# A change to a kernel

A Trainium2 kernel in Tile. Each change is traced through the code before it is run; then its result is given, and at the end why.

## The inputs

The reference program's inputs, by name, type and shape:

~~~text
x: float32 [2, 2048, 512]
cond_512: float32 [2, 256]
itok_BxS_0_999: int32 [2, 2048]
itok_BxS_0_4: int32 [2, 2048]
cond_64: float32 [2, 64]
fside_Bx32_0: float32 [2, 32]
mask_BxS_ik0: int32 [2, 2048]
L0_cond_weight: float32 [512, 512]
L0_cond_bias: float32 [512]
L0_cond_affine_w: float32 [512, 256]
L0_cond_affine_b: float32 [512]
L0_attn_alpha: float32 [1, 1, 512]
L0_attn_fc_w: float32 [512, 512]
L0_attn_fc_b: float32 [512]
L0_attn_fc_r_w: float32 [512, 512]
L0_attn_fc_r_b: float32 [512]
L0_attn_fc_i_w: float32 [512, 512]
L0_attn_fc_i_b: float32 [512]
L0_attn_fc_gate_w: float32 [512, 512]
L0_attn_fc_gate_b: float32 [512]
L0_attn_norm_w: float32 [512]
L0_attn_norm2_w: float32 [512]
L0_attn_mlp_gate_w: float32 [1536, 512]
L0_attn_mlp_gate_b: float32 [1536]
L0_attn_mlp_fc_w: float32 [1536, 512]
L0_attn_mlp_fc_b: float32 [1536]
L0_attn_out_w: float32 [512, 1536]
L0_attn_out_b: float32 [512]
L0_cond2_pw_g: float32 [500, 512]
L0_cond2_pw_b: float32 [500, 512]
L0_cond2_cp_g: float32 [5, 512]
L0_cond2_cp_b: float32 [5, 512]
L0_cond2_tm_g: float32 [5, 512]
L0_cond2_tm_b: float32 [5, 512]
L0_cond2_ms_g: float32 [3, 512]
L0_cond2_ms_b: float32 [3, 512]
L0_cond2_mem_W1: float32 [256, 512]
L0_cond2_mem_b1: float32 [512]
L0_cond2_mem_W2: float32 [512, 512]
L0_cond2_mem_b2: float32 [512]
L0_cond2_mem_g: float32 [512]
L0_cond2_mem_be: float32 [512]
L0_cond2_noi_W1: float32 [64, 512]
L0_cond2_noi_b1: float32 [512]
L0_cond2_noi_W2: float32 [512, 512]
L0_cond2_noi_b2: float32 [512]
L0_cond2_noi_g: float32 [512]
L0_cond2_noi_be: float32 [512]
L0_cond2_res_W1: float32 [32, 512]
L0_cond2_res_b1: float32 [512]
L0_cond2_res_W2: float32 [512, 512]
L0_cond2_res_b2: float32 [512]
L0_cond2_res_g: float32 [512]
L0_cond2_res_be: float32 [512]
L0_cond2_int_W1: float32 [3072, 512]
L0_cond2_int_b1: float32 [512]
L0_cond2_int_W2: float32 [512, 512]
L0_cond2_int_b2: float32 [512]
L0_cond2_int_g: float32 [512]
L0_cond2_int_be: float32 [512]
L0_cond2_aw: float32 [6]
L0_ffn_rhs: float32 [512, 512]
~~~

## The kernel

This version passes the check below. Parts that the changes do not touch are left out, as marked.

~~~python
from contextlib import ExitStack, nullcontext
import concourse.bass as bass
import concourse.tile as tile
from concourse import mybir
from concourse.bass import ts
from concourse.masks import make_identity
# ... lines 7 to 12 stand in the diff
PSUM = bass.MemoryType.PSUM
DRAM = bass.MemoryType.DRAM
P = 128
B, L, D, F = 2, 2048, 512, 1536
C = D // P
FC = F // P
T = 512
J = T // P
NB = B * L // T
PER_B = L // T
NT = B * L // P
S = 2 * T
NS = B * L // S
PER_S = L // S
G = 32
MAGIC = 12582912.0
_VECS = [
    ("L0_cond_bias", C), ("L0_cond_affine_b", C), ("L0_attn_alpha", C),
    ("L0_attn_norm_w", C), ("L0_attn_norm2_w", C),
    ("L0_attn_fc_b", C), ("L0_attn_fc_r_b", C), ("L0_attn_fc_i_b", C), ("L0_attn_fc_gate_b", C),
    ("L0_attn_mlp_gate_b", FC), ("L0_attn_mlp_fc_b", FC), ("L0_attn_out_b", C),
    ("L0_cond2_int_b1", C),
] + [(f"L0_cond2_{m}_{v}", C) for m in ("mem", "noi", "res") for v in ("b1", "b2", "g", "be")]
_COL = {}
_n = 0
for _name, _k in _VECS:
    _COL[_name] = _n
    _n += _k
_COL["cond_512"], _COL["cond_64"], _COL["fside"], _COL["aw"] = _n, _n + 4, _n + 6, _n + 8
NCOL = _n + 14
@with_exitstack
def adaln_attn_ffn(ctx: ExitStack, tc: tile.TileContext, a: dict, out: bass.AP):
    nc = tc.nc
    const = ctx.enter_context(tc.tile_pool(name="const", bufs=1))
    dram = ctx.enter_context(tc.tile_pool(name="dram", bufs=1, space=DRAM))
    small = ctx.enter_context(tc.tile_pool(name="small", bufs=2))
    def load_w(t, src):
        nc.sync.dma_start(t, src.rearrange("(c p) o -> p c o", p=P))
    cols = const.tile([P, NCOL], FP, name="cols")
    nc.sync.dma_start(cols, a["cols"])
    def col(name, k=0, n=1):
        at = _COL[name] + k
        return cols[:, at : at + n]
    scratch = [dram.tile([P, C, T], FP, tag=f"x2_{i}", name=f"x2_{i}") for i in range(NB)]
    y_d = [dram.tile([P, C, S], FP, tag=f"y_d{s}", name=f"y_d{s}") for s in range(NS)]
    hs_d = [dram.tile([P, C, S], FP, tag=f"hs_d{s}", name=f"hs_d{s}") for s in range(NS)]
    r_d = {
        (m, s): dram.tile([1, S], FP, tag=f"r{m}_d{s}", name=f"r{m}_d{s}")
        for m in (1, 2) for s in range(NS)
    }
    pp_d = [dram.tile([P, 4, FC // 2, T], FP, tag=f"pp_d{s}", name=f"pp_d{s}") for s in range(NS)]
    vs = [const.tile([P, C, B], FP, name=f"v_{m}") for m in range(3)]
    hv = const.tile([P, 3, C, B], FP, name="hv")
    styles = const.tile([P, C, B], FP, name="styles")
    dcoef = const.tile([P, C, B], FP, name="dcoef")
    kal = const.tile([P, C], FP, name="kal")
    wsm = const.tile([P, 6], FP, name="wsm")
    def refine(r, v, t):
        nc.vector.scalar_tensor_tensor(t, r, -0.5, v, ALU.mult, ALU.mult)
        nc.vector.tensor_mul(t, t, r)
        nc.vector.scalar_tensor_tensor(r, t, 1.5, r, ALU.add, ALU.mult)
    zones = {n: ctx.enter_context(tc.tile_pool(name=f"zone_{n}", bufs=1)) for n in "ABC"}
    ph1 = ctx.enter_context(ExitStack())
    wR = ph1.enter_context(tc.tile_pool(name="wR", bufs=4, side="right", reuse_waits="tile"))
    act = ph1.enter_context(ExitStack())
    mm_ps = act.enter_context(tc.tile_pool(name="mm_ps", bufs=8, space=PSUM))
    held = {}
    def mm(name):
        return mm_ps.tile([P, T], FP, tag="mm", name=name)
    def weight(name, zone=None):
        return (zones[zone] if zone else wR).tile([P, 7, 2, 2 * P], FP, tag="w", name=name)
    def part(w, *shape):
        n, m = shape
        return w.rearrange("p a b c -> p (a b c)")[:, : n * m].rearrange("p (n m) -> p n m", m=m)
    def combine(w):
        nc.gpsimd.tensor_add(w[:, 4], w[:, 2], w[:, 3])
        nc.gpsimd.tensor_sub(w[:, 5], w[:, 4], w[:, 0])
        nc.gpsimd.tensor_sub(w[:, 2], w[:, 0], w[:, 2])
        nc.gpsimd.tensor_sub(w[:, 6], w[:, 1], w[:, 5])
    def by_chunks(w):
        return w.rearrange("(c p) o -> p c o", p=P)
    def product(ps, ws, slot, xs, u, first, last):
        n = 2 * len(ws)
        for k in range(n):
            ins = nc.tensor.matmul(
                ps, ws[k // 2][:, slot, k % 2, ts(u, P)], xs[k],
                start=(first and k == 0), stop=(last and k == n - 1), skip_group_check=True,
            )
        return ins
    def paired(ws, xs, name, tap, out11, out12, out21, out22, at=()):
        U = (0, 1)
        def step(n, ps, slot, first, last, f):
            for u in U:
                product(ps[u], ws, slot, xs(n - 1), u, first, last)
# ... lines 107 to 110 left out
        k1, k2, k3 = {}, {}, {}
        def kept(k, n):
            def f(u):
                k[u] = tap(u, pa[u], n)
            return f
        def of_22(u):
            k3[u] = tap(u, pa[u], 3)
            out22(u, pd[u], k3[u])
        pa = [mm(f"{name}_a{u}") for u in U]
        step(1, pa, 0, True, False, kept(k1, 1))
        pb = [mm(f"{name}_b{u}") for u in U]
        step(2, pb, 1, True, True, lambda u: out11(u, pb[u], k1[u]))
        step(3, pa, 5, False, False, kept(k2, 2))
        pd = [mm(f"{name}_d{u}") for u in U]
# ... lines 125 to 128 left out
    def paired_in_place(ws, B11, B21, B12, B22, banks, tap, out11, out12, out21, out22,
                        then=(), added=None, shared=False, late=None):
        U = (0, 1)
        def step(ps, slot, X, first, last):
            X = [x[:, k, :] for x in X for k in range(x.shape[1])]
            if late and step.n < 2:
                n = len(ws) // 2
                for h in (0, 1):
                    for u in U:
                        ins = product(
                            ps[u], ws[n * h : n * h + n], slot, X[2 * n * h : 2 * n * h + 2 * n], u,
                            first and not h and not (u and shared), last and h,
                        )
                        if (step.n, u, h) in then:
                            then[step.n, u, h]()
                mids.append(ins)
            else:
                for u in U:
                    ins = held["ins"] = product(
                        ps[u], ws, slot, X, u, first and not (u and shared), last
                    )
                    if not u:
                        mids.append(ins)
                    if (step.n, u) in then:
                        then[step.n, u]()
            ends.append(ins)
            if step.n in then:
                then[step.n]()
# ... lines 157 to 194 left out
        if shared:
            less = tap(5, k2, kd)
            pe = banks("e")
            step(pe, 2, B12, True, True)
            k3 = tap(3, pe, less)
        else:
            step(pa, 2, B12, False, False)
            k3 = tap(3, pa, kd)
        more(3, pd)
        out22(pd, k3)
# ... lines 205 to 213 left out
    def operand_sums(Bt, name):
        t1, t2, t4 = (
            actp.tile([P, 2, T], FP, tag=f"T{k}", name=f"{name}_{k}", bufs=1) for k in (1, 2, 4)
# ... lines 217 to 231 left out
    def keep(u, ps, n):
        t = tp.tile([P, T], FP, tag="k", name=f"k{n}")
        nc.scalar.copy(t, ps)
# ... lines 235 to 238 left out
    def load_x(s):
        b, t0 = divmod(s, PER_S)
        t = halves(f"x_{s}")
        nc.sync.dma_start(t, by_chunks(a["xT"][b])[:, :, ts(t0, S)])
# ... lines 243 to 262 left out
    identb = const.tile([P, P], BF, name="identb")
# ... lines 264 to 266 left out
    def constants():
        groups = ident.rearrange("p (j r) -> p j r", r=G)
        nc.vector.memset(epsc, 1e-6)
        nc.vector.tensor_copy(identb, ident)
# ... lines 271 to 273 left out
    def rows_of(name, parts, t):
        ps = mm(f"{name}_r")
        for n, (v, w) in enumerate(parts):
            nc.tensor.matmul(ps[G * n : G * n + G], v, w, start=True, stop=True)
        nc.scalar.copy(t, ps)
    def columns_of(name, t, sel):
        n = sel.shape[1]
        ps = mm(f"{name}_c")[:, : C * n].rearrange("p (c n) -> p c n", n=n)
        for o in range(C):
            nc.tensor.matmul(ps[:, o, :], t[:, ts(o, P)], sel, start=True, stop=True)
        return ps
    idle = mm("idle")
    def busy(n):
        for _ in range(n):
            nc.tensor.matmul(idle[:, 0:P], ones, ones, start=True, stop=True)
    def styles_of():
        ps = mm("ps_styles")
        for o in range(C):
            for j in range(2):
                nc.tensor.matmul(
                    ps[:, o * B : o * B + B], affT[:, j, ts(o, P)], col("cond_512", j * B, B),
# ... lines 295 to 317 left out
        ps = columns_of("ps_dcoef", t, summing[:, 0:B])
# ... lines 319 to 372 left out
    def inv_rms(tot, m, s):
        n = S // 4
        held = {}
        def total():
            ps = held["ps"] = mm(f"rms{m}_{s}_ps")[:, :n]
            for j in range(4):
                nc.tensor.matmul(
                    ps[32 * j : 32 * j + 32], ones[:, 0:32], tot[0][:, ts(j, n)],
                    start=True, stop=True,
                )
        def log():
            t = row(f"rms{m}_{s}")
# ... lines 385 to 392 left out
            nc.vector.scalar_tensor_tensor(q, held["ps"], D * 1e-6, q, ALU.add, ALU.mult)
            nc.vector.tensor_scalar(q, q, -0.5 / D, 1.5, ALU.mult, ALU.add)
            nc.vector.tensor_mul(r, r, q)
        def store():
            r = held["r"]
            queue = nc.sync if (m, s) == (2, NS - 1) else nc.scalar
            for j in range(4):
                queue.dma_start(r_d[m, s][:, ts(j, n)], r[32 * j : 32 * j + 1])
        return total, log, exp, step, store
    def normed_halves(m, s, src, weight):
        Bt = halves(f"h{m}_{s}")
        nc.sync.dma_start(Bt, src)
        r = row(f"r{m}_{s}")
# ... lines 406 to 429 left out
    def cond(s):
# ... lines 431 to 457 left out
        def of(o):
            if o not in y:
                y[o] = row(f"y_{s}_{o}")
# ... lines 461 to 480 left out
            def f(u, ps, kept):
                nc.vector.scalar_tensor_tensor(
                    of(u + o)[:, half], ps, dcoef[:, u + o, b : b + 1], kept, ALU.mult, ALU.add
                )
                if o == 0 and half is b_:
                    clip(u)
# ... lines 487 to 512 left out
    def load_rec(o, behind):
        w = weight(f"w_rec_{o}", "C" if o == C - 1 else None)
        nc.vector.tensor_copy(w[0:1, 0:4, 0, 0:2 * P:P], behind)
        for u, (n1, n2) in enumerate((("w_r", "w_i"), ("w_fc", "w_g"))):
            for k, n in ((0, n1), (2, n2)):
                nc.sync.dma_start(
                    w[:, k : k + 2, :, ts(u, P)],
                    a[n].rearrange("(h c p) o -> p h c o", h=2, p=P)[:, :, :, ts(o, P)],
# ... lines 521 to 523 left out
    def links(s, o, r, i, f, g, last, new, tots):
        y = row(f"yr_{s}_{o}")
# ... lines 526 to 535 left out
        def scan():
            nc.vector.tensor_mul(i, f, i)
            nc.vector.tensor_tensor_scan(
                f, r, i, 0.0 if s % PER_S == 0 else last[:, o : o + 1], ALU.mult, ALU.add
# ... lines 540 to 561 left out
    def recur(s, last):
        new = small.tile([P, C], FP, tag="carry", name=f"carry_{s}")
        tots = []
        for o in range(C):
            r, i, f, g = (row(f"{n}_{s}_{o}") for n in "rifg")
# ... lines 567 to 575 left out
            def out21(u, ps):
                nc.scalar.copy((i, g)[u][:, a_], ps)
# ... lines 578 to 596 left out
            paired([w_rec[o]], xs, f"rec_{s}_{o}", keep, out1(a_), out1(b_), out21, out22, at)
            chain.clear()
            chain.update(links(s, o, r, i, f, g, last, new, tots))
        return new
    w_up = [None] * (FC // 2)
    def load_up(p, behind):
        w = weight(f"w_up_{p}", {1: "A", 2: "B", 5: "C"}.get(p))
        nc.vector.tensor_copy(w[0:1, 0:4, 0, 0:2 * P:P], behind)
        for u in range(2):
            for k, n in ((0, "w_mg"), (2, "w_mf")):
                nc.sync.dma_start(
                    w[:, k : k + 2, :, ts(u, P)],
                    a[n].rearrange("(h c p) f -> p h c f", h=2, p=P)[
                        :, :, :, ts(p + u * (FC // 2), P)
# ... lines 611 to 614 left out
    def up(s, xs, parts, at):
        for p in parts:
            fs = (p, p + FC // 2)
            gate = [row(f"gate_{s}_{f}") for f in fs]
            prod = [row(f"prod_{s}_{f}") for f in fs]
# ... lines 620 to 643 left out
            paired(
                [w_up[p]], xs, f"up_{s}_{p}", keep, out1(a_), out1(b_), out21, out22,
# ... lines 646 to 649 left out
    def load_dn(g):
        w = weight(f"w_dn_{g}")
        src = a["w_mo"].rearrange("(h c p) o -> p h c o", h=2, p=P)[:, :, 2 * g : 2 * g + 2, :]
        for k, o in ((0, 0), (2, D // 2)):
            for h in range(2):
                nc.sync.dma_start(w[:, k + h], src[:, h, :, o : o + D // 2])
# ... lines 656 to 686 left out
    rq = w3.tile([P, C, D], BF, name="rq", bufs=1)
# ... lines 688 to 691 left out
    onehot = w3.tile([P, NT, R], BF, name="onehot", bufs=1)
    tables = w3.tile([P, 4, D], BF, name="tables", bufs=1)
# ... lines 694 to 709 left out
    def down(s, then=()):
# ... lines 711 to 715 left out
        for o in range(C):
            t = dp.tile([P, S], FP, tag="res", name=f"res_{s}_{o}", bufs=4)
            nc.sync.dma_start(t, hs_d[s][:, o, :])
            for k, half in enumerate((a_, b_)):
                x = xr[2 * (o % 2) + k]
                nc.sync.dma_start(x, by_chunks(a["xT"][b])[:, o, ts(2 * t0 + k, T)])
# ... lines 722 to 725 left out
        def pair(f):
            return lambda *x: [f(u, *(y[u] if y is not None else None for y in x)) for u in (0, 1)]
        def tap(n, ps, less):
            kept = []
            for u in (0, 1):
                t = tmp(f"dk{n}")
                if n == 4:
                    held["dk"] = nc.scalar.copy(t, ps[u])
                else:
                    o, half = {1: (u, a_), 2: (u, b_), 3: (u + 2, b_)}[n]
                    if less:
                        nc.vector.tensor_sub(less[u], res[o][:, half], less[u])
                        nc.vector.tensor_add(t, ps[u], less[u])
# ... lines 739 to 745 left out
        return paired_in_place(
            w_dn, [b11], [b21], [b12], [b22],
            lambda n: [
                (d_ps if n == "d" else ab_ps).tile([P, T], FP, tag="s", name=f"dn_{s}_{n}{u}")
                for u in (0, 1)
            ], tap,
            pair(lambda u, ps, kept: store(u, a_, ps, kept)),
            pair(lambda u, ps, kept: store(u, b_, ps, kept)),
            pair(lambda u, ps: store(u + 2, a_, ps, res[u + 2][:, a_])),
            pair(lambda u, ps, kept: store(u + 2, b_, ps, kept)), then,
        )
    def mm(name):
# ... lines 758 to 776 left out
        ps = columns_of("ps_sh", held["w1"][:, C, :], apart.rearrange("p m b -> p (m b)"))
# ... lines 778 to 783 left out
    def over_channels(t, name):
        ps = mm(f"{name}_ps")
# ... lines 786 to 804 left out
        ps = columns_of(f"ps_sv_{m}", held[m][:, C, :], summing[:, 0:B])
# ... lines 806 to 838 left out
    def rhs_scales():
# ... lines 840 to 846 left out
        for n in range(C):
            nc.vector.tensor_scalar(
                rT[:, C, ts(n, P)], ones, s[:, 1, n : n + 1], None, ALU.mult
# ... lines 850 to 855 left out
    def rhs_rows():
        pb = mm("ps_rsbc")
        for n in range(C):
            nc.tensor.transpose(pb[:, ts(n, P)], held["rT"][:, C, ts(n, P)], ident)
        nc.vector.tensor_copy(rsbc, pb)
    def rhs_part(n):
        pt = mm(f"ps_rq_{n}")
        for c in range(C):
            nc.tensor.transpose(pt[:, ts(c, P)], held["rT"][:, n, ts(c, P)], ident)
        nc.vector.tensor_scalar(
            rq[:, :, ts(n, P)], pt.rearrange("p (c q) -> p c q", q=P), -127.0, None, ALU.max
        )
    def one_hots():
# ... lines 869 to 879 left out
        for k, (lo, hi) in enumerate(((0, 5), (5, 8), (8, 10))):
            shape = [P, NT, hi - lo]
            nc.vector.tensor_tensor(
                onehot[:, :, lo:hi], ids[:, k, :].unsqueeze(2).to_broadcast(shape),
                row_of[:, lo:hi].unsqueeze(1).to_broadcast(shape), ALU.is_equal,
            )
    TABLES = (("tm", 0, 5, R), ("ms", 5, 3, R + 5), ("cp", 0, 5, R + 8))
    gains_d = [
        dram.tile([len(TERMS) * m, D], BF, tag=f"gains_{n}", name=f"gains_{n}")
        for n, _, m, _ in TABLES
    ]
    def load_classes():
        t = held["cls"] = w14("classes")
        nc.vector.memset(betas_flat, 0.0)
        for k, (n, lo, m, _) in enumerate(TABLES):
            nc.sync.dma_start(t[0:m, k, :], a[n][:, 0:D])
            nc.sync.dma_start(t[0:m, 3 + k, :], a[n][:, D : 2 * D])
    def class_gains(k):
        m = TABLES[k][2]
        t = held["cls"][:m]
        for part in range(3):
            h = t[:, 6, :].bitcast(BF)[:, ts(part % 2, D)]
# ... lines 902 to 904 left out
            for q, (_, of) in enumerate(TERMS):
# ... lines 906 to 910 left out
    def class_biases():
        ps = mm("ps_betas")
        for k, (n, lo, m, means) in enumerate(TABLES):
            for at in (k, 3 + k):
                t = held["cls"][:, at, :]
                for c in range(C):
                    p = ps[:, (at * C + c) * 8 : (at * C + c) * 8 + m]
                    nc.tensor.transpose(p, t[0:m, ts(c, P)], ident[0:m, 0:m])
# ... lines 919 to 962 left out
    def scaled(k, rhs, behind=None):
        for c in range(C):
            if behind is None:
                nc.vector.tensor_scalar(rhs(c), rhs(c), wsm[:, k : k + 1], None, ALU.mult)
            else:
                with tc.issue_after(behind.ins):
                    nc.scalar.activation(rhs(c), rhs(c), AF.Identity, scale=wsm[:, k : k + 1])
    def vectors(of):
        ps = mm("ps_vec")
# ... lines 972 to 983 left out
    def quarters(first, second, behind=None):
        ws = [w3.tile([P, 7, 2, 2 * P], FP, tag="w", name=f"w_int_{first}_{g}") for g in (0, 1)]
        views = []
        for at, k in enumerate((first, second)):
            for g in (0, 1):
                for h in (0, 1):
                    nc.sync.dma_start(
                        ws[g][:, 2 * h + at],
                        block_of(k)[:, 2 * g : 2 * g + 2, ts(h, 2 * P)],
                    )
            views.append(lambda c, at=at: ws[c // 2][:, at : at + 3 : 2, c % 2, :])
            scaled(k, views[-1], behind)
# ... lines 996 to 1014 left out
    def second_weight():
        ws, _ = quarters(5, 0, held["dk"])
# ... lines 1017 to 1028 left out
    m2_ps = banks(ctx, "m2_ps", 4)
# ... lines 1030 to 1034 left out
    def place(name, *shape, dtype=FP):
        if name not in places:
            n = 1
            for k in shape:
                n *= k
            places[name] = io.tile([P, n], FP if dtype == FP else BF, name=name)
        t = places[name]
        if dtype != FP and t.dtype == FP:
            t = t.bitcast(dtype)
        if len(shape) == 2:
            return t.rearrange("p (a b) -> p a b", b=shape[1])
        return t
    carve(weight("zone_A", "A"), ("x2T0", 8), ("o4_0", 4), ("q0", 2))
    carve(weight("zone_C", "C"), ("x2n0", 8), ("o4_1", 4), ("z1T", 2))
    carve(weight("zone_B", "B"), ("pw0", 8), ("k0", 2), ("k1", 2), ("k2", 2))
    rows = place("rows", 3, D)
# ... lines 1051 to 1053 left out
    w2 = place("int_w2", C, D)
    load_w(w2, a["int_W2"])
    for name, n in (("qT0", 2), ("pw1", 8), ("mT", 8), ("q1", 2)):
        place(name, n * 256)
    PAIRS = (0, 1)
    def duo(t, q):
        return t[:, 2 * q : 2 * q + 2]
    turn = [0]
    def tr(name, dtype=FP):
        turn[0] ^= 1
        return tr_ps[turn[0]].tile([P, 2, D], dtype, tag="tr", name=name)
    def stats(mv, j, t, name):
        st = small.tile([P, 6], FP, tag="st", name=f"{name}_st_{j}", bufs=4)
        nc.vector.bn_stats(st, t)
        held["stats"] = nc.vector.bn_aggr(mv[:, j, :], st)
    def rstd_of(mv, name):
        n = mv.shape[1]
        r = small.tile([P, J], FP, tag="rstd", name=f"{name}_rstd", bufs=4)[:, :n]
        v = small.tile([P, 2, J], FP, tag="rv", name=f"{name}_rv", bufs=4)[:, :, :n]
        nc.vector.tensor_scalar(v[:, 0, :], mv[:, :, 1], 1e-5, None, ALU.add)
        held["root"] = nc.scalar.activation(r, v[:, 0, :], AF.Sqrt)
        nc.vector.reciprocal(r, r)
        refine(r, v[:, 0, :], v[:, 1, :])
        return r
    def normed(out_, in_, mv, r, j):
        return nc.vector.tensor_scalar(
            out_, in_, mv[:, j, 0:1], r[:, j : j + 1], ALU.subtract, ALU.mult
        )
    def to_channels(dst, q, src, name):
        pt = tr(name)
        for j in (0, 1):
            for c in range(C):
                nc.tensor.transpose(
                    pt[:, j, ts(c, P)], src[:, j, ts(c, P)], ident
                )
        nc.scalar.copy(
            dst[:, :, ts(q, 2 * P)].rearrange("p c (j t) -> p j c t", j=2),
            pt.rearrange("p j (c t) -> p j c t", t=P),
        )
    def block(tag, i=None):
        return place(tag if i is None else f"{tag}{i % 2}", C, T)
    def load(i):
        x2T = block("x2T", i)
        nc.sync.dma_start(x2T, scratch[i])
        return {"x2T": x2T}
    def gather(t, g):
        nc.gpsimd.indirect_dma_start(
            out=g, out_offset=None, in_=a["pw"],
            in_offset=bass.IndirectOffsetOnAxis(ap=idx_pw[:, t : t + 1], axis=0),
        )
    def as_rows(r, mv, name):
        v = small.tile([P, 2, J], FP, tag="fold", name=f"{name}_v", bufs=2)
        rows = small.tile([P, 2, J, len(TERMS)], BF, tag="rows", name=f"{name}_rows", bufs=4)
        nc.vector.tensor_copy(v[:, 0, :], r)
        nc.vector.scalar_tensor_tensor(v[:, 1, :], mv[:, :, 0], -1.0, r, ALU.mult, ALU.mult)
        at = 0
        for n in (3, 2, 1):
            nc.vector.tensor_copy(
                rows[:, :, :, at : at + n], v.unsqueeze(3).to_broadcast([P, 2, J, n])
            )
            if n > 1:
                nc.vector.tensor_sub(v, v, rows[:, :, :, at])
            at += n
        return rows
    NQ = len(TERMS)
    def by_tiles(name, i):
        z = place(name, 2, D, dtype=BF).rearrange("p a (j t) -> p a j t", t=P)
        if not i:
            nc.gpsimd.memset(z, 0.0)
        return z
    def spread(dst, i, of, rows):
        n = of.stop - of.start
        oh = onehot[:, i * J : i * J + J, of]
        return nc.vector.tensor_mul(
            dst, oh.unsqueeze(2).to_broadcast([P, J, NQ, n]),
            rows.unsqueeze(3).to_broadcast([P, J, NQ, n]),
        )
    def spread_in_groups(dst, i, of, rows):
        n = of.stop - of.start
        groups = dst.rearrange("p j (g x) -> p j g x", x=G)[:, :, :, : NQ * n]
        ins = spread(groups[:, :, 0, :].rearrange("p j (q n) -> p j q n", n=n), i, of, rows)
        nc.scalar.copy(
            groups[:, :, 1:4, :], groups[:, :, 0:1, :].to_broadcast([P, J, 3, NQ * n])
        )
        return ins
    def to_rows(dst, src):
        nc.sync.dma_start(
            dst.rearrange("p a (j t) -> p (a j) t", t=P),
            src.rearrange("p a j t -> p (a j t)"), transpose=True,
        )
    def norm_by_tokens(i, k, behind=()):
        def queued(n):
            return tc.issue_after(behind[n].ins) if behind else nullcontext()
        x2n = k["x2n"] = place(f"x2n{i % 2}", J, D)
        mv = small.tile([P, J, 2], FP, tag="mv", name=f"mv1_{i}", bufs=4)
        for q in PAIRS:
            if behind:
                turn[0] = 1
            with queued(q):
                pt = tr(f"tr_x_{i}_{q}")
                for j in (0, 1):
                    for c in range(C):
                        nc.tensor.transpose(
                            pt[:, j, ts(c, P)], k["x2T"][:, c, ts(2 * q + j, P)], ident
                        )
            nc.scalar.copy(duo(x2n, q), pt)
            for j in (2 * q, 2 * q + 1):
                stats(mv, j, x2n[:, j, :], f"s1_{i}")
        r = rstd_of(mv, f"r1_{i}")
        z1 = by_tiles("q0", i)
        rows = as_rows(r, mv, f"w1_{i}")
        spread_in_groups(z1[:, 0], i, slice(0, 5), rows[:, 0])
        ins = spread_in_groups(z1[:, 1], i, slice(5, 8), rows[:, 0])
        k["z1T"] = place("z1T", 2, T, dtype=BF)
        to_rows(k["z1T"], z1)
        k["ln"] = [place(f"o4_{q}", 2, D) for q in PAIRS]
        with tc.issue_after(ins.ins):
            for j in range(J):
                normed(k["ln"][j // 2][:, j % 2, :], x2n[:, j, :], mv, r, j)
        k["rows"] = rows
    def branch_by_tokens(i, k):
        ln = k["ln"]
        z2 = by_tiles("q1", i)
        of_means = z2[:, 1, :, 3 * R : NR].rearrange("p j (q r) -> p j q r", r=RB - R)
        nc.scalar.copy(
            z2[:, 1, :, 0 : 3 * R].rearrange("p j (n r) -> p j n r", r=R),
            onehot[:, i * J : i * J + J, :].unsqueeze(2).to_broadcast([P, J, 3, R]),
        )
        h0 = k["h0"] = []
        mv2 = small.tile([P, J, 2], FP, tag="mv", name=f"mv2_{i}", bufs=4)
        def pair_stats(q):
            for j in (0, 1):
                stats(mv2, 2 * q + j, h0[q][:, j, :], f"s2_{i}")
        for q in PAIRS:
            pw = place(f"pw{q}", 2, 2 * D)
# ... lines 1189 to 1198 stand in the diff
        rows = k["rows"]
        pair_stats(1)
        spread(of_means[:, :, :, 0:8], i, slice(0, 8), rows[:, 1])
        r = rstd_of(mv2, f"r2_{i}")
        rows = as_rows(r, mv2, f"w2_{i}")
        spread_in_groups(z2[:, 0], i, slice(0, 5), rows[:, 0])
        last = spread(of_means[:, :, :, 8:], i, slice(0, 5), rows[:, 1])
        k["z2T"] = place(f"z2T{i % 2}", 2, T, dtype=BF)
        if i:
            to_rows(k["z2T"], z2)
        else:
            k["z2"] = z2
            to_rows(k["z2T"][:, 1:2], z2[:, 1:2])
        return last
    def rows_of_first():
        pt = m2_ps.tile([P, D], BF, tag="mm", name="tr_z2")
        for j in range(J):
            nc.tensor.transpose(pt[:, ts(j, P)], k["z2"][:, 0, j, :], identb)
        nc.scalar.copy(k["z2T"][:, 0, :], pt)
    def by_tokens(i, k):
        norm_by_tokens(i, k)
# ... lines 1220 to 1226 stand in the diff
        z = k["z2T"][:, 0] if n == 2 else k["z1T"][:, n]
        rows = NQ * TABLES[n][2]
        ps = [tr(f"gain_{i}_{n}_{q}") for q in parts]
        for at, q in enumerate(parts):
            for c in (2 * q, 2 * q + 1):
                of = slice(G * c, G * c + rows)
                nc.tensor.matmul(
                    ps[at][:, c % 2, :], tables[of, n, ts(c, P)], z[of], start=True, stop=True
                )
        for at, q in enumerate(parts):
            held["gained"] = nc.vector.tensor_mul(duo(dst, q), ps[at], duo(src, q))
    h1s, o4s, mvs = {}, {}, {}
    H = T // 2
    def up(i, k, then):
        h1 = h1s[i] = block("h1")
        h_a, h_b = slice(0, H), slice(H, T)
        first, second = (k["x2T"], block("mT")), (block("tT"), block("hT", i))
        def banks(n):
            return m2_ps.tile([P, 2, H], FP, tag="mm", name=f"ps_h1_{i}_{n}").rearrange(
                "p u t -> u p t"
            )
        def both(ps):
            return ps.rearrange("u p t -> p u t")
# ... lines 1250 to 1256 stand in the diff
                nc.scalar.copy(t, both(ps))
            return t
        def silu(o, half, src):
            nc.scalar.activation(
                h1[:, o, half], src, AF.Silu, bias=col("L0_cond2_int_b1", o)
            )
        def added(n, ps):
            o, half = {1: (0, h_a), 2: (0, h_b), 3: (2, h_b), 4: (2, h_a)}[n]
            for u in (0, 1):
                nc.tensor.matmul(
                    ps[u], tables[:NR, 3, ts(o + u, P)], k["z2T"][:NR, 1, half],
                    start=False, stop=(n != 2), skip_group_check=True,
                )
        def out11(ps, kept):
            nc.vector.tensor_add(h1[:, 0:2, h_a], both(ps), kept)
        def out12(ps, kept):
            nc.vector.tensor_add(h1[:, 0:2, h_b], both(ps), kept)
            for o in (0, 1):
                silu(o, slice(0, T), h1[:, o, :])
        def out22(ps, kept):
            nc.vector.tensor_add(h1[:, 2:4, h_b], both(ps), kept)
            for o in (2, 3):
                silu(o, h_b, h1[:, o, h_b])
        def out21(ps, kept):
            nc.vector.tensor_add(h1[:, 2:4, h_a], both(ps), kept)
            for o in (2, 3):
                silu(o, h_a, h1[:, o, h_a])
        paired_in_place(
            w_int, *([t[:, :, h] for t in q] for h in (h_a, h_b) for q in (first, second)),
            banks, tap, out11, out12, out21, out22, then, added, True, None if i else behind_branch,
        )
    def down2(i, nxt):
        h1 = h1s.pop(i)
        o4 = o4s[i] = [place(f"o4_{q}", 2, D) for q in PAIRS]
        mv = mvs[i] = small.tile([P, J, 2], FP, tag="mv", name=f"mv3_{i}", bufs=4)
        for q in (1, 0):
            for j in (2 * q, 2 * q + 1):
                if nxt and j in (2, 3, 0):
                    gains(i + 1, nxt, (2, 3, 0).index(j))
                ps = m2_ps.tile([P, D], FP, tag="mm", name=f"ps_o_{i}_{j}")
                for c in range(C):
                    nc.tensor.matmul(
                        ps, h1[:, c, ts(j, P)], w2[:, c, :], start=(c == 0), stop=(c == C - 1)
                    )
                t = o4[q][:, j % 2, :]
                nc.vector.tensor_add(t, ps, b2_bc)
                stats(mv, j, t, f"s3_{i}")
    def gained(out_, in_, mean, r):
        nc.vector.scalar_tensor_tensor(out_, in_, mean, g_bc, ALU.subtract, ALU.mult)
        nc.vector.scalar_tensor_tensor(out_, out_, r, be_bc, ALU.mult, ALU.add)
    def largest(out_, t):
        nc.vector.tensor_reduce(out_, t, AX.X, ALU.max, apply_absolute_value=True)
    def shifted(t, inv):
        nc.vector.tensor_scalar(t, t, inv, MAGIC, ALU.mult, ALU.add)
    def rounded(qn, t):
        nc.vector.tensor_scalar(qn, t, -MAGIC, 127.0, ALU.add, ALU.min)
    def by_rhs(t, qT, scale, name):
        ps = m2_ps.tile([P, D], FP, tag="mm", name=name)
        for c in range(C):
            nc.tensor.matmul(
                ps, qT[:, ts(c, P)], rq[:, c, :], start=(c == 0), stop=(c == C - 1)
            )
        nc.vector.scalar_tensor_tensor(t, ps, scale, rsbc, ALU.mult, ALU.mult)
    out_t = out.rearrange("(n p) d -> p n d", p=P)
    def last_norm(i):
        o4, mv = o4s[i], mvs[i]
        r = rstd_of(mv, f"r3_{i}")
        qs = small.tile([P, 3, J], FP, tag="qs", name=f"qs_{i}")
        for q in PAIRS:
            for j in (0, 1):
                t, at = o4[q][:, j, :], 2 * q + j
                gained(t, t, mv[:, at, 0:1], r[:, at : at + 1])
            largest(qs[:, 0, 2 * q : 2 * q + 2], o4[q])
        quant_scale(qs[:, 1, :], qs[:, 2, :], qs[:, 0, :])
        return qs
    def int8_values(i, qs, q):
        t = o4s[i][q]
        for j in (0, 1):
            at = 2 * q + j
            shifted(t[:, j, :], qs[:, 2, at : at + 1])
        qn = place(f"q{q}", 2, D, dtype=BF)
        rounded(qn, t)
        nc.vector.tensor_scalar(qn, qn, -127.0, None, ALU.max)
        nc.sync.dma_start(
            place(f"qT{q}", 2, D, dtype=BF).rearrange("p j (c t) -> p (j c) t", t=P),
            qn.rearrange("p j d -> p (j d)"), transpose=True,
        )
    def int8_product(i, qs, x2n, q, behind):
        t, qT = o4s[i][q], place(f"qT{q}", 2, D, dtype=BF)
        for j in (0, 1):
            at = 2 * q + j
            with tc.issue_after(behind.ins):
                by_rhs(t[:, j, :], qT[:, j, :], qs[:, 1, at : at + 1], f"ps_f_{i}_{q}_{j}")
        nc.vector.tensor_add(t, t, duo(x2n, q))
        nc.sync.dma_start(out_t[:, i * J + 2 * q : i * J + 2 * q + 2], t)
    def part_norm(i, j):
        h1 = h1s[i]
        ps = m2_ps.tile([P, D], FP, tag="mm", name=f"ps_o_{i}_{j}")
        nc.tensor.matmul(ps, ones[0:1, :], b2_bc[0:1, :], start=True, stop=False)
        for c in range(C):
            nc.tensor.matmul(ps, h1[:, c, ts(j, P)], w2[:, c, :], start=False, stop=(c == C - 1))
        mv = small.tile([P, J, 2], FP, tag="mv", name=f"mv3_{i}_{j}", bufs=4)[:, 0:1]
        stats(mv, 0, ps, f"s3_{i}_{j}")
        r = rstd_of(mv, f"r3_{i}_{j}")
        t = place(f"o4_{j // 2}", 2, D)[:, j % 2, :]
        gained(t, ps, mv[:, 0, 0:1], r[:, 0:1])
        qs = small.tile([P, 3, J], FP, tag="qs4", name=f"qs_{i}_{j}", bufs=4)[:, :, 0:1]
        largest(qs[:, 0, :], t)
        quant_scale(qs[:, 1, :], qs[:, 2, :], qs[:, 0, :])
        shifted(t, qs[:, 2, :])
        qn = places["pw0"].bitcast(BF)[:, ts(j, D)]
        rounded(qn, t)
        return t, qs, qn
    def part_product(i, j, t, qs, qn):
        pt = tr(f"trq_{i}_{j}", BF)[:, 0, :]
        for c in range(C):
            nc.tensor.transpose(pt[:, ts(c, P)], qn[:, ts(c, P)], identb)
        qT = places["pw1"].bitcast(BF)[:, ts(j, D)]
        nc.vector.tensor_scalar(qT, pt, -127.0, None, ALU.max)
        by_rhs(t, qT, qs[:, 1, :], f"ps_f_{i}_{j}")
        nc.vector.tensor_add(t, t, place(f"x2n{i % 2}", J, D)[:, j, :])
        nc.sync.dma_start(out_t[:, i * J + j], t)
    with tc.high_priority():
# ... lines 1380 to 1385 stand in the diff
    gains(0, k, 1)
    pb = m2_ps.tile([P, D], FP, tag="mm", name="ps_bias")
    def beta(m, c):
        return betas_flat[:, (m * C + c) * RB : (m * C + c) * RB + G]
    for m, at, slots in ((0, 0, slice(1, 4, 2)), (2, 2, slice(1, 4, 2)), (1, 2, None), (3, 2, 2)):
        for c in range(C):
            w = w_int[at + c // 2]
            if slots is None:
                w = w[:, 0:1, c % 2, :].to_broadcast([P, 2, 2 * P])
            else:
                w = w[:, slots, c % 2, :]
            nc.tensor.matmul(
                pb[G * c : G * c + G, 2 * P if m == 3 else 0 :], beta(m, c), w,
                start=(m == 0), stop=(m == 3), skip_group_check=True,
            )
    nc.vector.tensor_add(bias, pb, bias)
    def class_bias():
        ps = m2_ps.tile([P, D], FP, tag="mm", name="ps_bias_sum")[:RB]
        nc.tensor.matmul(ps, summing[:, 0:RB], bias, start=True, stop=True)
        tab = place("q0", 2, D, dtype=BF)
        t = bias[:RB]
        for part in range(3):
            h = tab[:RB, part % 2, :]
            nc.scalar.copy(h, t if part else ps)
            if part < 2:
                with tc.issue_after(branch_rows.ins):
                    nc.vector.tensor_sub(t, t if part else ps, h)
            nc.sync.dma_start(tables[part * R : part * R + R, 3, :], h[0:R])
            for q, (_, of) in enumerate(TERMS):
                if of == part:
                    at = 3 * R + q * (RB - R)
                    nc.sync.dma_start(tables[at : at + RB - R, 3, :], h[R:RB])
    def times():
        with tc.issue_after(branch_rows.ins):
            gains(0, k, 0)
    def behind_branch(n):
        return tc.issue_after(held["gained"].ins if n else held["root"].ins)
    in_first = {
        (0, 1, 0): steps(class_bias, lambda: branch_by_channels(0, k)),
        (0, 0, 1): times,
        (0, 1, 1): rows_of_first,
# ... lines 1427 to 1435 stand in the diff
        then = {} if last else in_first
        if last:
            qs = []
            then[0] = lambda: qs.append(last_norm(i - 1))
            then[1] = lambda: [int8_values(i - 1, qs[0], q) for q in PAIRS]
            then[2] = lambda: int8_product(i - 1, qs[0], last["x2n"], 0, held["ins"])
# ... lines 1442 to 1448 stand in the diff
            def half():
                for j in (2, 3):
                    parts[j] = part_norm(i, j)
            then[6, 0] = half
        up(i, k, then)
        if nxt:
            down2(i, nxt)
        else:
            for j in (0, 1):
                parts[j] = part_norm(i, j)
            for j in (2, 3, 0, 1):
                part_product(i, j, *parts[j])
        last, k = k, nxt
def _arrays(i):
    import numpy as np
    def cat(*names):
        return np.concatenate([i[n] for n in names], axis=1)
    cols = np.zeros((P, NCOL), np.float32)
    for name, k in _VECS:
        cols[:, _COL[name] : _COL[name] + k] = i[name].reshape(k, P).T
    c512 = i["cond_512"].reshape(B, 2, P).transpose(2, 1, 0).reshape(P, 2 * B)
    cols[:, _COL["cond_512"] : _COL["cond_512"] + 2 * B] = c512
    cols[:64, _COL["cond_64"] : _COL["cond_64"] + B] = i["cond_64"].T
    cols[:32, _COL["fside"] : _COL["fside"] + B] = i["fside_Bx32_0"].T
    cols[:, _COL["aw"] : _COL["aw"] + 6] = np.broadcast_to(i["L0_cond2_aw"], (P, 6))
    def idx(n):
        return i[n].reshape(NT, P).T
    c2 = "L0_cond2_"
    got = {
        "cols": cols,
        "rows": np.stack([i[c2 + n] for n in ("int_b2", "int_g", "int_be")]),
        "xT": i["x"].transpose(0, 2, 1),
        "condT": i["L0_cond_weight"].T,
        "affT": i["L0_cond_affine_w"].T,
        "w_r": i["L0_attn_fc_r_w"].T,
        "w_i": i["L0_attn_fc_i_w"].T,
        "w_fc": i["L0_attn_fc_w"].T,
        "w_g": i["L0_attn_fc_gate_w"].T,
        "w_mg": i["L0_attn_mlp_gate_w"].T,
        "w_mf": i["L0_attn_mlp_fc_w"].T,
        "w_mo": i["L0_attn_out_w"].T,
        "pw": cat(c2 + "pw_g", c2 + "pw_b"),
        "cp": cat(c2 + "cp_g", c2 + "cp_b"),
        "tm": cat(c2 + "tm_g", c2 + "tm_b"),
        "ms": cat(c2 + "ms_g", c2 + "ms_b"),
        "idx_pw": idx("itok_BxS_0_999"),
        "idx_c": idx("itok_BxS_0_4"),
        "idx_m": idx("mask_BxS_ik0"),
        "int_W1": i[c2 + "int_W1"],
        "int_W2": i[c2 + "int_W2"],
        "rhsT": i["L0_ffn_rhs"].T,
    }
    for m in ("mem", "noi", "res"):
        for w in ("W1", "W2"):
            got[f"{m}_{w}"] = i[f"{c2}{m}_{w}"]
    return {k: np.ascontiguousarray(v) for k, v in got.items()}
def kernel(**inputs):
    import numpy as np
    import concourse.bacc as bacc
    from concourse.bass_utils import run_bass_kernel_spmd as run
    arrays = _arrays({k: np.asarray(v) for k, v in inputs.items()})
    nc = bacc.Bacc("TRN2", target_bir_lowering=False, num_devices=1)
    aps = {
        k: nc.dram_tensor(f"in_{k}", v.shape, mybir.dt.from_np(v.dtype), kind="ExternalInput").ap()
        for k, v in arrays.items()
    }
    out = nc.dram_tensor("out_y", (B * L, D), FP, kind="ExternalOutput").ap()
    with tile.TileContext(nc) as tc:
        adaln_attn_ffn(tc, aps, out)
    r = run(nc, [{f"in_{k}": v for k, v in arrays.items()}], core_ids=[0])
    return r.results[0]["out_y"].reshape(B, L, D)
~~~

## The check

Each version is built for the chip and then run in the instruction-level simulator with its race detector on. The run must end, and the outputs must be finite and agree with the reference within bounds. A version can fail by a data race, a semaphore race, a deadlock, NaN or inf, wrong values, a read of memory that it has not written, or a refusal by the build. The simulator fills memory that was never written with NaN and refuses most reads of bytes that still belong to an earlier tile. Tile gives a tile its slot at its first write; tiles of one tag take their slots in the order in which the code first writes them, while other ready work may be reordered; a deadlock over slots is found when the kernel is built. The race detector takes semaphore waits and drains, with what follows from them, as order. Queue order serves between TensorE's matmuls and transposes, except in the row-tile case below; on another engine it does not order a compute instruction's write after an earlier compute instruction's read, whatever the distance. It also counts as data races, when nothing orders them, two engines on one PSUM bank and 32-partition quadrant, reads included; two matmuls from different row tiles of one tiling mode into one bank and quadrant; and two Pool instructions in which different Q7 cores both read or both write the same 16 partitions, the cores being counted from each operand's start partition. A wait on an engine's compute instruction covers its earlier compute instructions. Most reads of SBUF or PSUM bytes last written under another tensor's name are refused, padding included.

## Change 1, to the kernel above

~~~diff
--- before.py
+++ after.py
@@ -7,6 +7,7 @@
 from concourse._compat import with_exitstack
 FP = mybir.dt.float32
 BF = mybir.dt.bfloat16
+U16 = mybir.dt.uint16
 AF = mybir.ActivationFunctionType
 ALU = mybir.AluOpType
 AX = mybir.AxisListType
@@ -1189,10 +1190,12 @@
             h0.append(pw[:, :, 0:D])
             for j in (0, 1):
                 gather(i * J + 2 * q + j, pw[:, j, :])
+        def pair(q):
             nc.vector.tensor_mul(h0[q], ln[q], h0[q])
-            nc.vector.tensor_add(h0[q], h0[q], pw[:, :, D : 2 * D])
-            if not q:
-                pair_stats(0)
+            nc.vector.tensor_add(h0[q], h0[q], place(f"pw{q}", 2, 2 * D)[:, :, D : 2 * D])
+        pair(0)
+        pair_stats(0)
+        k["pair"] = pair
         k["rest"] = z2, of_means, mv2, pair_stats
     def rows_by_tokens(i, k):
         z2, of_means, mv2, pair_stats = k["rest"]
@@ -1220,7 +1223,24 @@
         branch_by_tokens(i, k)
     def branch_by_channels(i, k):
         for q in PAIRS:
-            to_channels(block("hT", i), q, k["h0"][q], f"tr_h_{i}_{q}")
+            if not i:
+                to_channels(block("hT", i), q, k["h0"][q], f"tr_h_{i}_{q}")
+                continue
+            pw = place(f"pw{q}", 2, 2 * D).bitcast(U16)
+            nc.scalar.copy(
+                pw[:, :, 2 * D :].rearrange("p j (s d) -> p j s d", s=2),
+                pw[:, :, : 2 * D].rearrange("p j (d s) -> p j s d", s=2),
+            )
+            for j in (0, 1):
+                nc.sync.dma_start(
+                    pw[:, j, : 2 * D].bitcast(BF).rearrange("p (n t) -> p n t", t=P),
+                    pw[:, j, 2 * D :].bitcast(BF), transpose=True,
+                )
+                t = block("hT", i)[:, :, ts(2 * q + j, P)].bitcast(U16)
+                nc.scalar.copy(
+                    t.rearrange("p c (t s) -> p s c t", s=2),
+                    pw[:, j, : 2 * D].rearrange("p (s c t) -> p s c t", s=2, c=C),
+                )
     def gains(i, k, n, parts=PAIRS):
         dst = block("hT", i) if n == 2 else block(("tT", "mT")[n])
         src = dst if n == 2 else k["x2T"]
@@ -1250,7 +1270,7 @@
         def tap(n, ps, less):
             t = place(f"k{ {1: 0, 4: 1, 2: 2, 5: 1, 3: 1, 6: 2}[n]}", 2, H)
             if n == 5:
-                nc.vector.tensor_sub(t, ps, less)
+                held["less"] = nc.vector.tensor_sub(t, ps, less)
             elif n == 3:
                 held["k3"] = nc.vector.tensor_add(t, both(ps), less)
             else:
@@ -1380,6 +1400,7 @@
         k = load(0)
         norm_by_tokens(0, k, (ends[4], mids[5]))
         branch_by_tokens(0, k)
+        k["pair"](1)
         branch_rows = rows_by_tokens(0, k)
     first_block = ExitStack()
     first_block.enter_context(tc.manual_schedule(engines={mybir.EngineType.PE}))
@@ -1427,9 +1448,9 @@
         (1, 0, 0): lambda: gains(0, k, 2),
         1: first_block.close,
     }
-    def behind_k3(i, k):
-        with tc.issue_after(held["k3"].ins):
-            rows_by_tokens(i, k)
+    def behind(name, f, *args):
+        with tc.issue_after(held[name].ins):
+            f(*args)
     last = None
     for i in range(NB):
         nxt = load(i + 1) if i + 1 < NB else None
@@ -1442,7 +1463,8 @@
             then[3, 0] = lambda: int8_product(i - 1, qs[0], last["x2n"], 1, held["ins"])
         if nxt:
             then[3] = lambda: by_tokens(i + 1, nxt)
-            then[6, 0] = lambda: behind_k3(i + 1, nxt)
+            then[5] = lambda: behind("less", nxt["pair"], 1)
+            then[6, 0] = lambda: behind("k3", rows_by_tokens, i + 1, nxt)
             then[6] = lambda: branch_by_channels(i + 1, nxt)
         else:
             parts = {}
~~~

### Trace

1. The hunks in order.
   - A `U16` name is added.
   - `branch_by_tokens` no longer runs the multiply and add of pair 1. Both become `pair(q)`; `pair(0)` and `pair_stats(0)` run at once, and `k["pair"]` carries the function on. Tiles: pw0, pw1, o4_0, o4_1.
   - `branch_by_channels` keeps the PE transposes (`tr_ps` banks) for block 0. For i>0 it uses a ScalarE split, two DMA transposes per pair and ScalarE merges into `hT{i%2}`.
   - `tap` stores `held["less"]`.
   - Block 0 calls `k["pair"](1)` before `rows_by_tokens`.
   - `behind` generalises `behind_k3`.
   - `then[5]` runs pair 1 behind `less`.

2. Is pair 1 done before its readers? For block 0, `k["pair"](1)` stands directly before `branch_rows = rows_by_tokens(0, k)`, whose `pair_stats(1)` reads `h0[1]`. For later blocks the lambdas come in the order `then[3]` (gathers), `then[5]` (pair 1), `then[6, 0]` (`pair_stats(1)`), `then[6]` (channels). `paired_in_place` tests `(step.n, u) in then` after each product and `step.n in then` at the end of a step, so (6,0) follows 5 and precedes 6. Each `h0[1]` read is issued after both writes, and Tile tracks the dependencies.

3. Does `held["less"]` exist at `then[5]`? It is set in `less = tap(5, k2, kd)` under `if shared`, and `up` passes `True`. That line stands before `step(pe, 2, B12, True, True)`. `k3 = tap(3, pe, less)` follows that step and must precede (6,0), which reads `held["k3"]` in the passing code. So the `pe` step is number 5 at the latest, and `less` is traced before the end of step 5. The numbering lines are left out, but this inference needs only the printed ones. `tensor_sub` returns an object with `.ins`, just as `tensor_add` does for `held["k3"]`. The edge runs from an earlier DVE instruction to later ones on the same engine, so it makes no cycle.

4. Does anything overwrite `ln[1]` (o4_1) or pw1 in the longer interval? `normed` writes o4 at `then[3]`. `int8_product(i-1, ..., 1, ...)`, which uses o4_1, is at (3,0), before `then[3]`. `down2(i)` writes o4 only after `up` has returned. `part_norm` writes o4 only when `nxt` is None. pw1 is next gathered at `then[3]` of the following block. In the last block `part_product` uses `places["pw1"]`, after h0 has been consumed. Nothing intervenes between the normalised values and pair 1.

5. Closure check: `pair` closes over `ln` and `h0` of its own call, and `nxt` in the lambda is used within the same trip of the loop. `h0` has two entries after the loop, since `h0.append` ran for q=0 and q=1. `pair_stats(0)` comes after `pair(0)`.

6. Shapes of the split. `place("pw0", 2, 2*D)` is [128, 2, 1024] fp32; as uint16 it is [128, 2, 2048]. Columns 0..1023 are h0 (512 fp32), and 1024..2047 are the gathered additive half. The copy takes source `(d s) -> s d`, that is [128,2,2,512] at steps 1 and 2, to destination `(s d)` of the same shape. The additive half is dead by then: `pair(q)` read it, and the write after that read is a cross-engine dependency that Tile synchronises. h0 is read by `pair_stats` earlier in the trace. Source and destination do not overlap.

7. Are bits kept? The ScalarE computes in fp32 internally according to the Trainium skill. A uint16 is at most 65535, so conversion both ways is exact for an identity copy. Had the copy been in bf16, NaN patterns could have mattered; as integers they do not.

8. DMA transposes: for each j, the source is [128, 1024] of 2-byte elements and the destination `(n t)` is [128, 8, 128]. This is the shape of `qT{q}` in `int8_values`: output[p, n, t] = input[t, 128n+p]. The source column is s·512 + d with d = 128c+p, so n = 4s+c, which is the merge's `(s c t)` with c=4. The destination is the h0 half of the same j, and the source the other half: 1024 elements each, disjoint. Byte starts 0, 2048, 4096 and 6144 from the tile start are multiples of 32. The partition count is 128, the dtype two bytes, the queue `nc.sync`, all inside the stated transpose constraints. The write over h0 follows the split's read, tracked by Tile.

9. Two transposing streams? The skill warns of silent corruption when transposes from different queues are in flight together. Every printed transpose (`to_rows`, `int8_values`, the new ones) is issued on `nc.sync`, one stream. The gathers on Pool do not transpose.

10. Merge: `hT[:, :, ts(2q+j, 128)]` as uint16 is [128, 4, 256]; `(t s) -> s c t` gives [128, 2, 4, 128], matching the source view. For token t and channel 128c+p, s=0 writes the low half-word and s=1 the high. First trip q=0, j=0 fills tokens 0..127; last trip q=1, j=1 fills 384..511. All 512 tokens of `hT` are written, under its own name, before `gains(i+1, nxt, 2)` in `down2`. SBUF narrow writes at element-aligned addresses are legal; the 4-byte rule belongs to PSUM.

11. Does dropping `to_channels` upset the banks? It called `tr` twice per block, each flipping `turn`, so the parity of later calls is unchanged. No PSUM access is added. ScalarE now waits for the DMA within its queue; the DMA waits for earlier work, such as the split copy and the statistics' reads of h0, so no cycle forms. The manual PE order covers block 0, which keeps its transposes.

12. Could the bf16 label on low half-words trip a finiteness check? About one low half in 256 has the eight exponent bits all set and reads as a NaN in bf16. The DMA moves equal dtypes without a cast and nothing computes on these values; the following reader is uint16. Even a quieted NaN would alter one low mantissa bit of an fp32. Whether the simulator inspects a DMA's values the Trainium skill does not say; that stays the main residual risk.

13. Space: no new name is placed; `hT1` and pw0/pw1 were already there.

14. No fault follows from the printed lines. The riskiest access is the in-place reuse of pw: h0 overwritten by its own transpose. It is closed by the order `then[6, 0]` (statistics) before `then[6]`, with Tile's tracked dependencies. The bf16 NaN patterns come second. A pass is expected.

Verdict before the run: it passes the check (chance of passing: 73 in 100).

### Result

The version produced NaN or inf.

~~~text
NonfiniteError: zone_B_4903 has 271 nan elements, 0.206756591796875%
~~~

## Trying a fix

Step 12 names it. 271 of 131072 elements is 0.20676%, one [128, 1024] transpose operand of pw0 in zone B; half are low half-words, 1 in 256 NaN as bf16, so about 256. The integer halves must keep their integer label through the DMA.

~~~diff
--- before.py
+++ after.py
@@ -1234,6 +1234,6 @@
             for j in (0, 1):
                 nc.sync.dma_start(
-                    pw[:, j, : 2 * D].bitcast(BF).rearrange("p (n t) -> p n t", t=P),
-                    pw[:, j, 2 * D :].bitcast(BF), transpose=True,
+                    pw[:, j, : 2 * D].rearrange("p (n t) -> p n t", t=P),
+                    pw[:, j, 2 * D :], transpose=True,
                 )
                 t = block("hT", i)[:, :, ts(2 * q + j, P)].bitcast(U16)
~~~

Both sides of the transpose stay `U16`, two bytes wide, so no bit pattern can read as NaN and the layout, byte ranges and dependencies are unchanged. The new risk is the build: the Trainium skill's DMA page lists bf16 and fp16 for the transpose, and a strict dtype test would refuse uint16. A test by element size would pass it. No tile or space is added. Wrong values hidden behind the first error remain a smaller risk. Chance of passing: 77 in 100.

The patched version passed the check.

The run confirms the bf16 label as the fault and shows that the build and the simulator accept uint16 in this transpose; the patched version was not run on a chip. The patch only quiets the check: the same bytes move in the same order under an integer label. It gives up no part of the change. "1 in 256 NaN" counts infinities too: NaN alone is 127 in 32768, about 254 of 65536.

## Why change 1 failed

The deciding rule comes from the check: NaN or inf fails a version, and the result shows that this reaches a bf16 DMA operand on which no engine computes. Before the change, `to_channels` transposed whole fp32 values on TensorE, so no low half stood alone under a float label.

A chip is likely unharmed: the Trainium skill's DMA page gives the X-bar transpose as a reordering, with casts for the Pool queue only, and the next reader takes uint16.

On a chip. Only the checker objects to this; by the code and the pages no harm to the result on a chip follows (not run).

The trace in hindsight. Step 12 asked the right question and then weighed it too lightly. It relied on "nothing computes on these values" and left open whether such an operand escapes the check.

The check lists "NaN or inf" among the failures without limiting it to the outputs. With 65536 low halves per transpose, step 12's rate makes the event practically certain on every schedule if operands are inspected. It deserved first rank, not a residual risk.

Step 7 settled the bits only for the uint16 copies: "as integers they do not". The DMA below them dropped that label with `.bitcast(BF)`; the patched version keeps it.

Step 12 called the NaN patterns "the main residual risk", yet step 14 named the in-place reuse of pw as the riskiest access and put them second. The run reversed the order of step 14, and its "No fault follows from the printed lines" was false: the bf16 label on the low halves is printed in the diff. The patched version keeps that reuse and passes.

To carry over. When a change moves fp32 halves under a 16-bit float label, count the low halves that read as NaN (about one in 256 for bf16) and treat a check for NaN on the way as applying to that operand, even in a pure DMA.
